# A change to a kernel

A Trainium2 kernel in raw Bass. Each change is traced through the code before it is run; then its result is given, and at the end why.

## The inputs

From the reference program:

~~~python
kernel_name = 'mk_recurrent_d2_jaxref_r4_be57a7'
~~~

The reference program's inputs, by name, type and shape:

~~~text
L0_attn_x: float32 [2, 2048, 256]
L0_attn_Wq: float32 [256, 256]
L0_attn_Wk: float32 [256, 256]
L0_attn_Wv: float32 [256, 256]
L0_attn_Wo: float32 [256, 256]
L0_ffn_router_w: float32 [256, 8]
L0_ffn_w1: float32 [8, 256, 1024]
L0_ffn_w2: float32 [8, 1024, 256]
L1_attn_W_qkv: float32 [256, 3072]
L1_attn_W_out: float32 [1024, 256]
L1_ffn_Wr: float32 [8, 256]
L1_ffn_We: float32 [8, 256, 256]
~~~

## The kernel

This version passes the check below. Parts that the changes do not touch are left out, as marked.

~~~python
from contextlib import ExitStack
import concourse.bass as bass
from concourse import mybir
F32 = mybir.dt.float32
BF16 = mybir.dt.bfloat16
F32R = mybir.dt.float32r
U32 = mybir.dt.uint32
I32 = mybir.dt.int32
ALU = mybir.AluOpType
ACT = mybir.ActivationFunctionType
X = mybir.AxisListType.X
P = 128
B, S, D = 2, 2048, 256
T = B * S
NT = T // P
CH = 512
TC = CH // P
NC = T // CH
KD = D // P
E = 8
H = 16
EPS = 1e-5
NEG = -1e30
FAR = 1e30
HIGHEST = 3.0e38
HD = D // H
# ... lines 27 to 30 left out
GH = 4
# ... lines 32 to 36 left out
PARTS = ((0, 0), (0, 1), (1, 0))
DH = 64
J = H * DH
# ... lines 40 to 50 left out
class Chain:
    def __init__(self, eng, sem):
        self.eng, self.sem, self.base, self.k = eng, sem, 0, 0
    def link(self, ins):
        self.k += 1
        ins.then_inc(self.sem, 1)
        self.eng.wait_ge(self.sem, self.base + self.k)
# ... lines 58 to 60 left out
    def sb(self, name, shape, dt=F32):
        return self.ctx.enter_context(self.nc.sbuf_tensor(self.prefix + name, shape, dt))
# ... lines 63 to 66 left out
def build_constants(nc, keep):
    with ExitStack() as ctx:
        st = Stage(nc, ctx, "c_")
# ... lines 70 to 72 left out
        def _(pool):
            ch = Chain(pool, pool_step)
            ch.link(pool.memset(keep["identity"][:, :], 0.0))
            ch.link(pool.affine_select(out=keep["identity"][:, :], in_=keep["identity"][:, :], compare_op=ALU.not_equal,
                                       fill=1.0, base=0, pattern=[[-1, P]], channel_multiplier=1))
            ch.link(pool.tensor_copy(keep["identity16"][:, :], keep["identity"][:, :]))
            ch.link(pool.memset(keep["ones16"][:, :], 1.0))
            ch.link(pool.affine_select(out=keep["before16"][:, :], in_=keep["ones16"][:, :], compare_op=ALU.is_gt,
                                       fill=0.0, base=0, pattern=[[1, P]], channel_multiplier=-1))
            ch.link(pool.memset(keep["zero16"][:, :], 0.0))
            ch.link(pool.affine_select(out=keep["mask_qk"][:, :], in_=keep["zero16"][:, :], compare_op=ALU.is_ge,
                                       fill=NEG, base=0, pattern=[[-1, P]], channel_multiplier=1))
            ch.link(pool.iota(keep["expert"][:, :, :], pattern=[[1, E], [0, NT]], base=0, channel_multiplier=0,
                              allow_small_or_imprecise_dtypes=True))
            ch.link(pool.iota(keep["expert8"][:, :, :], pattern=[[1, E], [0, NT]], base=E, channel_multiplier=0,
                              allow_small_or_imprecise_dtypes=True))
            for name, span in (("running0", NT), ("running1", NT // B)):
# ... lines 90 to 92 left out
def first_max(vec, ch, keep, logits, out_max, equal, first, onehot):
    ch.link(vec.tensor_reduce(out_max, logits.rearrange("p e t -> p t e"), X, ALU.max))
    ch.link(vec.tensor_tensor(equal, logits, out_max.unsqueeze(1).to_broadcast([P, E, NT]), ALU.is_equal))
    ch.link(vec.scalar_tensor_tensor(out=equal, in0=equal, scalar=-float(E), in1=keep["expert8"][:, :, :],
                                     op0=ALU.mult, op1=ALU.add))
    ch.link(vec.tensor_reduce(first, equal.rearrange("p e t -> p t e"), X, ALU.min))
    ch.link(vec.tensor_tensor(onehot, keep["expert"][:, :, :], first.unsqueeze(1).to_broadcast([P, E, NT]), ALU.is_equal))
def places(vec, ch, keep, running, tile_before, tile_total, total, scanned, place):
# ... lines 101 to 104 left out
    ch.link(vec.tensor_tensor(scanned, scanned, total, ALU.subtract))
# ... lines 106 to 119 left out
def low_part(eng, low, src, high):
    return eng.tensor_tensor(low, src, high.bitcast(F32), ALU.subtract)
# ... lines 122 to 125 left out
    for _ in range(3):
        ch.link(vec.scalar_tensor_tensor(out=half, in0=out, scalar=-0.5, in1=out, op0=ALU.mult, op1=ALU.mult))
        ch.link(vec.tensor_tensor(half, half, value, ALU.mult))
        ch.link(vec.scalar_tensor_tensor(out=out, in0=half, scalar=1.5, in1=out, op0=ALU.add, op1=ALU.mult))
ROOT_STEPS = 12
NORM_STEPS = ROOT_STEPS + 3
def layer_norm(vec, ch, src, dst, stats, mv, var, half, rstd, spare, before_write):
    for t in range(TC):
        ins = vec.bn_stats(stats[:, t, :], src[:, t, :])
# ... lines 135 to 137 left out
        ins = vec.bn_aggr(mv[:, t, :], stats[:, t, :])
# ... lines 139 to 142 left out
    for t in range(TC):
        ins = vec.tensor_scalar(dst[:, t, :], src[:, t, :], mv[:, t, 0:1], rstd[:, t:t + 1], ALU.subtract, ALU.mult)
    return ins
def stage_project(nc, io, keep, dram, early):
    with ExitStack() as ctx:
        st = Stage(nc, ctx, "p_")
# ... lines 149 to 165 left out
        pst = [st.ps(f"pst{k}", [P, CH]) for k in range(KD)]
# ... lines 167 to 192 left out
        def _(sp):
# ... lines 194 to 198 left out
            for n, name in enumerate(("wq", "wk")):
# ... lines 200 to 221 left out
            for c in range(NC - 4, NC):
# ... lines 223 to 225 left out
                if c == NC // B + 1:
                    for u in range(2):
                        for m in range(4):
                            sp.wait_ge(parts_stored[u][m], 16 * NC // B // 2)
                        sp.wait_ge(v_stored[u], 16 * NC // B // 2)
# ... lines 231 to 236 left out
        def _(vec):
            vec.memset(keep["zero"][:, :], 0.0)
            ch = Chain(vec, dve_step)
            def split_weights():
                vec.wait_ge(weights_landed, 64)
                for n, (hi, lo, src) in enumerate(((wqk_r[0][:, :, :, :], wqk_r[1][:, :, :, :], wqk[:, :, :, :]),
# ... lines 243 to 246 left out
            def normalise(c, n, u):
# ... lines 248 to 251 left out
                ch.base, ch.k = NORM_STEPS * c, 0
                layer_norm(vec, ch, xin[:, u, :, :], xn[:, u, :, :], stats[:, u, :, :], mv[:, u, :, :], var[:, u, :],
                           half[:, u, :], rstd[:, u, :], spare[:, :], before_write).then_inc(xn_ready, 1)
            def front(c, n, u):
                vec.wait_ge(high_ready, c + 1)
                wait(vec, v_ready, TC * ago(c))
                for k in range(KD):
                    ins = vec.tensor_tensor(xnt[u][1][:, k, :], pst[k][:, :], xnt[u][0][:, k, :].bitcast(F32), ALU.subtract)
# ... lines 260 to 262 left out
            def back(c, n, u):
                def rest_of(m):
                    wait(vec, parts_ready, 4 * (c - 1) + m + 1)
                    vec.wait_ge(first_part, 4 * c + m + 1)
                    vec.scalar_tensor_tensor(out=rest[:, m, :], in0=psq[m][:, :], scalar=HD ** -0.5 if m < 2 else 1.0,
                                             in1=parts[:, u, m, 0, :], op0=ALU.mult, op1=ALU.subtract).then_inc(rest_ready, 1)
                def third(m):
                    vec.wait_ge(second_part, 4 * c + m + 1)
                    vec.tensor_tensor(parts[:, u, m, 2, :], rest[:, m, :], parts[:, u, m, 1, :], ALU.subtract
# ... lines 272 to 280 left out
        def _(act):
            def front(c, n, u):
                act.wait_ge(turned, c + 1)
                wait(act, v_ready, TC * ago(c))
                act.copy(xnt[u][0][:, 0, :], pst[0][:, :])
                act.copy(xnt[u][0][:, 1, :], pst[1][:, :]).then_inc(high_ready, 1)
            def back(c, n, u):
                def first(m):
# ... lines 289 to 292 left out
                def second(m):
                    act.wait_ge(rest_ready, 4 * c + m + 1)
                    act.copy(parts[:, u, m, 1, :], rest[:, m, :]).then_inc(second_part, 1)
                def take_v(t):
# ... lines 297 to 299 left out
                    act.copy(vout[:, u, t, :], psv[t % 2][:, 0:D])
                    act.copy(logits[:, :, bass.ds(c * TC + t, 1)].rearrange("p e t -> p (e t)"),
                             psv[t % 2][:, D:D + E]).then_inc(v_copied, 1)
                for m in range(4):
                    first(m)
# ... lines 305 to 310 left out
        def _(pe):
            def product(bank, stationary, moving):
                pairs = [(k, a, b) for k in range(KD) for a, b in ((0, 0), (1, 0), (0, 1))]
                for n, (k, a, b) in enumerate(pairs):
                    ins = pe.matmul(bank, stationary(a, k), moving(b, k), start=(n == 0), stop=(n == len(pairs) - 1))
                return ins
            def front(c, n, u):
                pe.wait_ge(xn_ready, c + 1)
                wait(pe, xnt_ready, c)
                for t in range(TC):
                    for k in range(KD):
                        ins = pe.transpose(pst[k][:, t * P:(t + 1) * P], xn[:, u, t, k * P:(k + 1) * P],
# ... lines 323 to 343 left out
def attention_plan():
# ... lines 345 to 359 left out
    for g in range(GROUPS):
        for n, u in enumerate(maxima):
# ... lines 362 to 368 left out
        at = done / total
# ... lines 370 to 387 left out
    for n, (g, c, j) in enumerate(pairs):
# ... lines 389 to 409 left out
RING = 3
def load_group(eng, dram, qa, kb, rows, g, qk_signal, v_signal):
    first, u = (g // 2) * GH * HD, g % 2
    for r, part in enumerate(PARTS_K):
        eng.dma_start(kb[u][r * HD:(r + 1) * HD, :, :],
                      dram["qk_parts"][1, part, first:first + GH * HD, u * S:(u + 1) * S]
                      .rearrange("(h d) n -> d h n", d=HD)).then_inc(qk_signal, 16)
    for r, part in enumerate(PARTS_Q):
        for h in range(GH):
            eng.dma_start(qa[u][r * HD:(r + 1) * HD, :, h, :],
                          dram["qk_parts"][0, part, first + h * HD:first + (h + 1) * HD, u * S:(u + 1) * S]
                          .rearrange("d (c n) -> d c n", n=CH)).then_inc(qk_signal, 16)
    eng.dma_start(rows[u][:, :, :], dram["v"][u * S:(u + 1) * S, first:first + GH * HD].rearrange("(j p) d -> p j d", p=P)
                  ).then_inc(v_signal, 16)
PARTS_Q, PARTS_K = (0, 0, 1, 1, 0, 2), (0, 1, 0, 1, 2, 0)
class EarlyGroup:
    def __init__(self, nc, ctx):
        st = Stage(nc, ctx, "g_")
# ... lines 428 to 431 left out
        self.logits = st.sb("logits", [P, E, NT])
        self.qk_landed, self.v_landed = st.sem("qk_landed"), st.sem("v_landed")
        self.set_up = st.sem("set_up")
def stage_attention(nc, io, keep, dram, early):
# ... lines 436 to 442 left out
    with ExitStack() as ctx:
        st = Stage(nc, ctx, "a_")
# ... lines 445 to 448 left out
        probs = st.sb("probs", [P, 4, 2, CH])
# ... lines 450 to 454 left out
        sums = st.sb("sums", [P, CH])
# ... lines 456 to 458 left out
        top = st.sb("top", [P, NT])
        first = st.sb("first", [P, NT])
        big = {n: st.sb("r_" + n, [P, E, NT]) for n in ("equal", "onehot", "shifted", "expd", "scanned", "place")}
        onehot16 = st.sb("onehot16", [P, E, NT], BF16)
        counts = st.sb("counts", [P, 2, E, NT])
        small = st.sb("small", [P, 5, NT])
        ring = [st.ps(f"ring{k}", [P, CH]) for k in range(RING)]
        pss = [st.ps(f"pss{k}", [P, 2, CH]) for k in range(2)]
# ... lines 467 to 482 left out
        def _(pool):
# ... lines 484 to 495 left out
            for k in range(n):
                pool.dma_start(table[:, k * CH:(k + 1) * CH], keep["zero"][:, :]).then_inc(cleared, 16)
            idx = 0
            for s, r in plan:
                if s[0] == "S" and s[2:] == (QC - 1, 0, 0):
# ... lines 501 to 503 left out
                    if g in SCATTER_AT:
                        pool.wait_ge(cleared, 16 * n)
                        pool.wait_ge(slots_ready, 1)
                        for t in range(SCATTER_AT.index(g), NT, len(SCATTER_AT)):
# ... lines 508 to 511 left out
                if s[0] == "S" and s[4] % 2 == 1:
                    _, g, c, j, h = s
                    if j >= TC * c:
                        lo = (j - TC * c) * P
                        seen = probs[:, idx % 4, :, lo:lo + P]
                        pool.wait_ge(exp_done, idx + 1)
                        pool.affine_select(out=seen, in_=seen, compare_op=ALU.is_ge, fill=0.0, base=0,
                                           pattern=[[0, 2], [1, P]], channel_multiplier=-1).then_inc(future_cleared, 1)
                    idx += 1
            pool.wait_ge(scattered, 16 * NT)
# ... lines 522 to 544 left out
        def _(pe):
            def a_step(s, r):
                _, g, h, i, k = s
                keys = min(CH, (i + 1) * P - k * CH)
                diagonal = k == i // TC
                u, bank = g % 2, ring[r % RING]
                wait(pe, ring_taken, r + 1 - RING)
                ins = pe.matmul(bank[:, 0:keys], qa[u][0:QR, i // TC, h, (i % TC) * P:(i % TC + 1) * P],
                                kb[u][0:QR, h, k * CH:k * CH + keys], start=True, stop=not diagonal)
                if diagonal:
                    ins = pe.matmul(bank[:, keys - P:keys], keep["identity16"][:, :], keep["mask_qk"][:, :],
# ... lines 556 to 560 left out
            for s, r in plan:
# ... lines 562 to 573 left out
                elif s == ("RT", ROUTE_COUNT):
# ... lines 575 to 577 left out
                    pe.matmul(ring[r % RING][:, 0:E * NT], keep["before16"][:, :], oh, start=True, stop=True)
                    pe.matmul(ring[r % RING][:, E * NT:2 * E * NT], keep["ones16"][:, :], oh, start=True, stop=True
                              ).then_inc(ring_full, 1)
                elif s[0] == "S":
# ... lines 582 to 594 left out
                    ins = pe.matmul(pss[idx % 2][:, e, lo:CH], kb[u][0:MR, h, j * P:(j + 1) * P],
# ... lines 596 to 599 left out
                elif s[0] == "PV":
# ... lines 601 to 611 left out
                    for h in range(GH):
                        ins = pe.matmul(acc[32 * h:32 * h + 32, lo:CH], vg[u][:, j, h, :],
                                        probs[:, 2 * (pv % 2) + h // 2, h % 2, lo:CH],
# ... lines 615 to 627 left out
        def _(act):
# ... lines 629 to 636 left out
            for s, r in plan:
# ... lines 638 to 642 left out
                elif s[0] == "S" and s[4] % 2 == 1:
# ... lines 644 to 647 left out
                    act.activation(probs[:, idx % 4, :, lo:CH], pss[idx % 2][:, :, lo:CH], ACT.Exp).then_inc(exp_done, 1)
# ... lines 649 to 651 left out
                elif s[0] == "COPY":
# ... lines 653 to 655 left out
                    act.copy(sums[:, :], acc[:, :]).then_inc(sums_copied, 1)
# ... lines 657 to 661 left out
        def _(vec):
# ... lines 663 to 665 left out
            den, kept, chosen, clipped, slot = (small[:, k, :] for k in range(5))
            by_tile, flat = "p e t -> p t e", "p e t -> p (e t)"
            def spread(ap):
                return ap.unsqueeze(1).to_broadcast([P, E, NT])
            def route(n, r):
# ... lines 671 to 677 left out
                elif n == 3:
                    ch.link(vec.tensor_reduce(first[:, :], equal.rearrange(by_tile), X, ALU.min))
                elif n == 4:
                    ch.link(vec.tensor_tensor(onehot, keep["expert"][:, :, :], spread(first[:, :]), ALU.is_equal))
                elif n == 5:
                    vec.tensor_copy(onehot16[:, :, :], onehot).then_inc(onehot_ready, 1)
                    vec.tensor_tensor(shifted, L, spread(top[:, :]), ALU.subtract).then_inc(shifted_ready, 1)
# ... lines 685 to 692 left out
                elif n == 8:
                    ch.link(vec.tensor_tensor(scanned, scanned, total, ALU.subtract))
# ... lines 695 to 711 left out
                elif n == 17:
                    ch.link(vec.scalar_tensor_tensor(out=slot, in0=first[:, :], scalar=float(CAP0), in1=clipped,
                                                     op0=ALU.mult, op1=ALU.add))
                elif n == 18:
                    ch.link(vec.tensor_copy(keep["slot_get"][:, :], slot))
                elif n == 19:
                    ch.link(vec.scalar_tensor_tensor(out=clipped, in0=kept, scalar=-SKIP, in1=slot,
# ... lines 719 to 723 left out
            for s, r in plan:
                bank = ring[r % RING]
                if s[0] == "A":
                    _, g, h, i, k = s
                    keys = min(CH, (i + 1) * P - k * CH)
                    vec.wait_ge(ring_full, r + 1)
                    vec.tensor_reduce(best[:, i // TC, h * TC + i % TC, k:k + 1], bank[:, 0:keys], X, ALU.max
                                      ).then_inc(ring_taken, 1)
                elif s[0] == "M":
# ... lines 733 to 736 left out
                    ch.link(vec.tensor_tensor(neg_rest[:, :], neg[:, :], neg_parts[:, 0, :], ALU.subtract))
                    ch.link(vec.tensor_copy(neg_parts[:, 1, :], neg_rest[:, :]))
                    vec.tensor_tensor(neg_parts[:, 2, :], neg_rest[:, :], neg_parts[:, 1, :], ALU.subtract
                                      ).then_inc(m_split, 1)
                elif s[0] == "MT":
# ... lines 742 to 744 left out
                    vec.tensor_copy(neg_rows[:, c % 2, :], bank[0:3 * GH * TC, 0:P // 2].bitcast(BF16)).then_inc(ring_taken, 1)
                elif s[0] == "RT":
                    route(s[1], r)
                elif s[0] == "O":
                    _, g, c = s
                    vec.wait_ge(ring_full, r + 1)
                    t4 = bank[:, :].rearrange("p (t h x) -> p t h x", t=TC, h=GH)
# ... lines 752 to 756 left out
def stage_experts(nc, io, keep, dram):
    ST = CAP0 // P
    PIECES = 2 * KD
    with ExitStack() as ctx:
        st = Stage(nc, ctx, "e_")
# ... lines 762 to 770 left out
        pst = [st.ps(f"pst{k}", [P, CAP0]) for k in range(KD)]
# ... lines 772 to 788 left out
        def weight_piece(u, m):
            if m < KD:
                return w1[u][:, m, :], w1_r[u][0][:, m, :], w1_r[u][1][:, m, :]
            some = slice((m - KD) * FT // KD, (m - KD + 1) * FT // KD)
            return w2[u][:, some, :], w2_r[u][0][:, some, :], w2_r[u][1][:, some, :]
        def low_piece(eng, e, u, m, ready):
            src, high, low = weight_piece(u, m)
            eng.wait_ge(w_high, PIECES * e + m + 1)
            eng.tensor_tensor(low, src, high.bitcast(F32), ALU.subtract).then_inc(ready, 1)
# ... lines 798 to 821 left out
        def _(pe):
            def turn(e, u, landed_count):
                pe.wait_ge(landed[u], landed_count)
                wait(pe, rows_ready, e)
                for t in range(ST):
                    for k in range(KD):
                        ins = pe.transpose(pst[k][:, t * P:(t + 1) * P], rows[:, u, t, k * P:(k + 1) * P],
# ... lines 829 to 831 left out
            for e, u, i, last in experts(pe):
# ... lines 833 to 837 left out
                for f in range(FT):
                    wait(pe, gelu_ready, FT * e + f - 3)
                    pairs = [(k, a, b) for k in range(KD) for a, b in PARTS]
                    for n, (k, a, b) in enumerate(pairs):
# ... lines 842 to 846 left out
                for t in range(ST):
                    wait(pe, y_taken, ST * e + t - 1)
                    for f in range(FT):
                        if t == 0:
                            pe.wait_ge(hidden_ready, FT * e + f + 1)
                        for a, b in PARTS:
                            ins = pe.matmul(psy[t % 2][:, :], hidden[u][a][:, f, t * P:(t + 1) * P], w2_r[u][b][:, f, :],
                                            start=(f == 0 and (a, b) == PARTS[0]),
                                            stop=(f == FT - 1 and (a, b) == PARTS[-1]))
                    ins.then_inc(y_ready, 1)
        @block.scalar
        def _(act):
            def high_piece(u, m):
                src, high, _ = weight_piece(u, m)
                act.copy(high, src).then_inc(w_high, 1)
            def high_rows(e, u):
                act.wait_ge(turned, e + 1)
                wait(act, h_ready, FT * (e - 1))
                act.copy(rows_r[u][0][:, 0, :], pst[0][:, :])
                act.copy(rows_r[u][0][:, 1, :], pst[1][:, :]).then_inc(turn_high, 1)
# ... lines 867 to 869 left out
            for e, u, i, last in experts(act):
                for f in range(FT):
# ... lines 872 to 877 left out
                    act.copy(hidden[u][0][:, f, :], gelu[:, f % 4, :]).then_inc(h_high, 1)
# ... lines 879 to 888 left out
        def _(vec):
            def low_rows(e, u):
                vec.wait_ge(turn_high, e + 1)
                for k in range(KD):
                    ins = vec.tensor_tensor(rows_r[u][1][:, k, :], pst[k][:, :], rows_r[u][0][:, k, :].bitcast(F32),
                                            ALU.subtract)
# ... lines 895 to 898 left out
            for e, u, i, last in experts(vec):
                for f in range(FT):
                    vec.wait_ge(h_high, FT * e + f + 1)
                    vec.tensor_tensor(hidden[u][1][:, f, :], gelu[:, f % 4, :], hidden[u][0][:, f, :].bitcast(F32),
                                      ALU.subtract).then_inc(hidden_ready, 1)
# ... lines 904 to 910 left out
def stage_join(nc, io, keep, dram):
    with ExitStack() as ctx:
        st = Stage(nc, ctx, "j_")
# ... lines 914 to 929 left out
        logits = st.sb("logits", [P, E, NT])
        names3 = ("equal", "onehot0", "onehot1", "both", "masked", "total", "scanned", "place", "fits")
        big = {n: st.sb("r_" + n, [P, E, NT]) for n in names3}
        both16 = st.sb("both16", [P, E, NT], BF16)
        small = {n: st.sb("s_" + n, [P, NT]) for n in ("top0", "top1", "first0", "first1", "gap", "ratio", "den", "w0", "w1")}
        pst = [st.ps(f"pst{k}", [P, CH]) for k in range(KD)]
        psx = [st.ps(f"psx{k}", [P, CH]) for k in range(KD)]
        pss = [st.ps(f"pss{k}", [P, 2, D]) for k in range(2)]
        psl = st.ps("psl", [P, TC, E])
        psc = st.ps("psc", [P, 2, E * NT])
        EARLY = 6
        piece = st.sb("piece", [P, EARLY, J])
        pieces = []
        for k in range(KD):
            for n in range(3):
                at = slice(n * J, (n + 1) * J)
                pieces.append((io["w_qkv"][k * P:(k + 1) * P, at], *(keep["wqkv"][r][:, k, at] for r in range(2))))
            for n in range(E * D // J):
                es = slice(n * J // D, (n + 1) * J // D)
# ... lines 949 to 972 left out
        def _(sp):
# ... lines 974 to 983 left out
            def load_piece(m):
                into = piece[:, m % EARLY, :]
                if len(pieces[m][0].shape) == 3:
                    into = into.rearrange("p (e d) -> p e d", d=D)
                if m >= EARLY:
                    sp.wait_ge(piece_ready, m - EARLY + 1)
                sp.dma_start(into, pieces[m][0]).then_inc(piece_landed[m % EARLY], 16)
# ... lines 991 to 1025 left out
        def _(pe):
# ... lines 1027 to 1035 left out
            def front(c, n, u):
                pe.wait_ge(in_landed[u], 32 * (n + 1))
                wait(pe, ot_ready, c)
                for t in range(TC):
                    for k in range(KD):
                        ins = pe.transpose(pst[k][:, t * P:(t + 1) * P], oin[:, u, t, k * P:(k + 1) * P],
# ... lines 1042 to 1047 left out
                for t in range(TC):
                    for k in range(KD):
                        ins = pe.matmul(pss[t // 2][:, t % 2, :], ot[:, u, k, t * P:(t + 1) * P], wo[:, k, :],
# ... lines 1051 to 1068 left out
        def _(act):
            def high_piece(m):
                act.wait_ge(piece_landed[m % EARLY], 16 * (m // EARLY + 1))
                act.copy(pieces[m][1], piece[:, m % EARLY, :]).then_inc(piece_high, 1)
            def take_logits(c):
                act.wait_ge(l_ready, c + 1)
                act.copy(logits[:, :, bass.ds(c * TC, TC)].rearrange("p e t -> p t e"), psl[:, :, :]).then_inc(l_taken, 1)
            def front(c, n, u):
                act.wait_ge(o_turned, c + 1)
                wait(act, s_ready, ago(c))
                act.copy(ot[:, u, 0, :], pst[0][:, :])
                act.copy(ot[:, u, 1, :], pst[1][:, :]).then_inc(ot_ready, 1)
# ... lines 1081 to 1088 left out
            def back(c, n, u):
                act.wait_ge(x_turned, c + 1)
                wait(act, xnt_stored[u], 16 * n)
                act.copy(xnt[:, u, 0, :], psx[0][:, :])
                act.copy(xnt[:, u, 1, :], psx[1][:, :]).then_inc(xnt_ready, 1)
# ... lines 1094 to 1105 left out
        def _(vec):
            ch = Chain(vec, dve_step)
            def front(c, n, u):
                ch.base, ch.k = NORM_STEPS * c, 0
# ... lines 1110 to 1112 left out
                for k in range(2):
                    ins = vec.tensor_tensor(silu[:, u, 2 * k:2 * k + 2, :], pss[k][:, :, :], silu[:, u, 2 * k:2 * k + 2, :],
# ... lines 1115 to 1124 left out
            ch.base, ch.k = NORM_STEPS * NC, 0
# ... lines 1126 to 1131 left out
            ch.link(vec.tensor_tensor(b["both"], b["onehot0"], b["onehot1"], ALU.add))
            vec.tensor_copy(both16[:, :, :], b["both"]).then_inc(onehot_ready, 1)
            vec.tensor_tensor(s["gap"], s["top1"], s["top0"], ALU.subtract).then_inc(gap_ready, 1)
# ... lines 1135 to 1141 left out
            for w, oh in (("w0", "onehot0"), ("w1", "onehot1")):
                ch.link(vec.tensor_tensor(b[oh], b[oh], s[w].unsqueeze(1).to_broadcast([P, E, NT]), ALU.mult))
            ch.link(vec.tensor_tensor(b["both"], b["onehot0"], b["onehot1"], ALU.add))
            ch.link(vec.tensor_tensor(keep["coef"][:, :, :].rearrange("p t e -> p e t"), b["both"], b["fits"], ALU.mult))
PAIRS = H // 2
def window_steps():
# ... lines 1148 to 1151 left out
    for p in range(PAIRS):
# ... lines 1153 to 1164 left out
    if s[0] == "W":
        return "act"
    if s[0] == "E":
        return "dve"
    if s[0] == "T":
        return "act"
    return "dve"
class Uses:
    def __init__(self, kinds, ahead, steps):
        self.kinds = kinds
        self.ahead = ahead
        self.every = [s for s in steps if s[0] in kinds]
        assert len(ahead) % 2 == 0 and len(self.every) % 2 == 0
    def emptied(self, who, t):
        return sum(emptier(s) == who for s in self.ahead) + t * sum(emptier(s) == who for s in self.every)
    def filled(self, t):
        return len(self.ahead) + t * len(self.every)
    def within(self, order, n, who=None):
        mine = [s for s in order if s[0] in self.kinds][:n]
        return len([s for s in mine if who is None or emptier(s) == who])
    def index(self, order, step):
        return [s for s in order if s[0] in self.kinds].index(step)
def stage_windows(nc, io, keep, dram, out):
    steps = window_steps()
    ending_steps = [s for s in steps if s[0] != "X"]
    last_steps = [s for s in ending_steps if s[0] not in ("W", "QR", "KR", "R")]
    work = Uses(("W", "E"), [("W", n) for n in range(6)], steps)
    turns = Uses(("T", "R"), [("R", n) for n in range(4)], steps)
    with ExitStack() as ctx:
# ... lines 1194 to 1200 stand in the diff
        raw = st.sb("raw", [P, 2, J])
# ... lines 1202 to 1209 stand in the diff
        probs = st.sb("probs", [P, 4, 2, 2 * P])
        pt = st.sb("pt", [P, 2, 4, P])
        ot = st.sb("ot", [P, PAIRS, P])
        y = st.sb("y", [P, D])
        sig = st.sb("sig", [P, D])
        res = st.sb("res", [P, 2, D])
        psw = [st.ps(f"psw{k}", [P, CH]) for k in range(2)]
        pss = [st.ps(f"pss{k}", [P, 2, 2 * P]) for k in range(2)]
        pst = [st.ps(f"pst{k}", [P, 4, P]) for k in range(2)]
        pso = st.ps("pso", [P, 4, P])
        psy = st.ps("psy", [P, D])
        pool_set = st.sem("pool_set")
        x_high, x_ready, turn_high = st.sem("x_high"), st.sem("x_ready"), st.sem("turn_high")
        rope_landed = [st.sem(f"rope_landed{u}") for u in range(2)]
        xt_landed = [st.sem(f"xt_landed{u}") for u in range(2)]
        x1_landed = [st.sem(f"x1_landed{u}") for u in range(2)]
        work_ready, s_ready, t_ready = st.sem("work_ready"), st.sem("s_ready"), st.sem("t_ready")
        work_taken = {w: st.sem("work_taken_" + w) for w in ("act", "dve")}
        turn_taken = {w: st.sem("turn_taken_" + w) for w in ("act", "dve")}
        top_ready, exp_ready, inv_ready, p_ready = (st.sem("top_ready"), st.sem("exp_ready"), st.sem("inv_ready"),
                                                    st.sem("p_ready"))
        pv_done, ot_ready, y_ready, out_ready = st.sem("pv_done"), st.sem("ot_ready"), st.sem("y_ready"), st.sem("out_ready")
        q_rotated, k_rotated = st.sem("q_rotated"), st.sem("k_rotated")
        sig_ready, res_step = st.sem("sig_ready"), st.sem("res_step")
        stored = [st.sem(f"stored{u}") for u in range(2)]
        dve_step, pool_step = st.sem("dve_step"), st.sem("pool_step")
        keys_cleared = st.sem("keys_cleared")
        block = ctx.enter_context(nc.Block())
        out_rows = out.rearrange("b s d -> (b s) d")
        def tiles(eng):
# ... lines 1240 to 1247 stand in the diff
        def rotary(eng, r, n, table):
            src = raw[:, r, :]
            cos, sin, minus_sin = (rope[:, table, k, :] for k in range(3))
            if n < 2:
                return eng.tensor_tensor(heads(crossed[:, r, :])[:, :, n, :], heads(src)[:, :, 1 - n, :],
                                         (minus_sin, sin)[n].unsqueeze(1).to_broadcast(wide), ALU.mult)
            half = slice((n % 2) * J // 2, (n % 2 + 1) * J // 2)
            if n < 4:
                return eng.tensor_tensor(rot[:, r, half].rearrange("p (h x) -> p h x", x=DH // 2),
                                         src[:, half].rearrange("p (h x) -> p h x", x=DH // 2),
                                         cos.unsqueeze(1).to_broadcast([P, H, DH // 2]), ALU.mult)
            return eng.tensor_tensor(rot[:, r, half], rot[:, r, half], crossed[:, r, half], ALU.add)
        @block.sync
        def _(sp):
            def load_x(at, u):
                sp.dma_start(xnt[:, u, :, :], dram["xnt1"][:, :, bass.ds(at, P)].rearrange("k p n -> p k n")
                             ).then_inc(xt_landed[u], 16)
            def load_rope(at, u):
                sp.dma_start(rope[:, u, :, :], io["rope"][bass.ds(at, P), :, :]).then_inc(rope_landed[u], 16)
            for u in range(2):
                load_x(u * P, u)
                load_rope(u * P, u)
            for t, u, i, order in tiles(sp):
                at = snap(sp, t * P)
                if not (isinstance(t, int) and t >= NT - 2):
                    ahead = snap(sp, (t + 2) * P)
                    sp.wait_ge(x_ready, t + 1)
                    load_x(ahead, u)
                    sp.wait_ge(q_rotated, t + 1)
                    sp.wait_ge(k_rotated, t + 1)
                    load_rope(ahead, u)
                sp.wait_ge(out_ready, t + 1)
                sp.dma_start(out_rows[bass.ds(at, P), :], res[:, u, :]).then_inc(stored[u], 16)
            for u in range(2):
                sp.wait_ge(stored[u], 16 * (NT // 2))
        @block.gpsimd
        def _(pool):
            ch = Chain(pool, pool_step)
            def low_rows(tile, u):
                pool.wait_ge(x_high, tile + 1)
                pool.tensor_tensor(xr[1][:, u, :, :], xnt[:, u, :, :], xr[0][:, u, :, :].bitcast(F32), ALU.subtract
                                   ).then_inc(x_ready, 1)
            def rotate(n, t, taken, table, landed):
                if n == 0:
                    pool.wait_ge(rope_landed[table], landed)
                    wait(pool, work_taken["act"], taken)
                    wait(pool, t_ready, turns.filled(t))
                    wait(pool, k_rotated, t + 1)
                ins = rotary(pool, 1, n, table)
                if n < 5:
                    ch.link(ins)
# ... lines 1299 to 1310 stand in the diff
            for n in range(6):
                rotate(n, -1, 4, 0, 16)
            start = ch.k
            for t, u, i, order in tiles(pool):
                ch.base, ch.k = start + t * 5, 0
                for s in order:
                    if s[0] == "N":
                        p = s[1]
                        wait(pool, inv_ready, PAIRS * t + p + 1)
                        pool.tensor_tensor(probs[:, p % 4, :, :], probs[:, p % 4, :, :],
                                           inv[:, :, p:p + 1].to_broadcast([P, 2, 2 * P]), ALU.mult).then_inc(p_ready, 1)
                    elif s[0] == "KR":
                        rotate(s[1], t, work.emptied("act", t) + 4, 1 - u, 16 * (i + 1 + u))
                    elif s[0] == "X":
                        low_rows(t + 2, u)
        @block.tensor
        def _(pe):
            def bank_free(use, taken, order, t, n):
                if n < 2:
                    for who in ("act", "dve"):
                        wait(pe, taken[who], use.emptied(who, t))
                else:
                    before = [s for s in order if s[0] in use.kinds][n - 2]
                    who = emptier(before)
                    wait(pe, taken[who], use.emptied(who, t) + use.within(order, n - 1, who))
            def widths(bank, src, moving):
                pairs = [(k, a, b) for k in range(KD) for a, b in PARTS]
                for m, (k, a, b) in enumerate(pairs):
                    ins = pe.matmul(psw[bank][:, :], xr[a][:, src, k, :], moving(b, k),
                                    start=(m == 0), stop=(m == len(pairs) - 1))
                return ins
            def project(n, bank, src):
                widths(bank, src, lambda r, k: wqkv[r][:, k, n * CH:(n + 1) * CH]).then_inc(work_ready, 1)
            def turn(n, bank, tile):
                pe.wait_ge(q_rotated if n < 2 else k_rotated, tile + 1)
                for j in range(4):
                    pair = 4 * (n % 2) + j
                    ins = pe.transpose(pst[bank][:, j, :], rot[:, n // 2, pair * P:(pair + 1) * P], keep["identity"][:, :])
                ins.then_inc(t_ready, 1)
            pe.wait_ge(x_ready, 1)
            for n in range(6):
                wait(pe, work_taken["act"], n - 1)
                project(n, n % 2, 0)
            for n in range(4):
                if n >= 2:
                    pe.wait_ge(turn_taken["dve"], n - 1)
                turn(n, n % 2, 0)
            pe.wait_ge(pool_set, 1)
            for t, u, i, order in tiles(pe):
                w = r = 0
                for s in order:
                    if s[0] == "S":
                        p = s[1]
                        if p == 0:
# ... lines 1365 to 1375 stand in the diff
                        if s[1] == 0:
                            pe.wait_ge(x_ready, t + 2)
                        project(s[1], w % 2, 1 - u)
                        w += 1
                    elif s[0] == "E":
                        bank_free(work, work_taken, order, t, w)
                        widths(w % 2, u, lambda r, k: we[r][:, k, 2 * s[1]:2 * s[1] + 2, :]).then_inc(work_ready, 1)
                        w += 1
                    elif s[0] == "T":
                        p = s[1]
# ... lines 1386 to 1393 stand in the diff
                    elif s[0] == "R":
                        bank_free(turns, turn_taken, order, t, r)
                        turn(s[1], r % 2, t + 1)
                        r += 1
                    elif s[0] == "PV":
                        p = s[1]
                        n = turns.index(order, ("T", p))
                        who = emptier(("T", p))
                        wait(pe, turn_taken[who], turns.emptied(who, t) + turns.within(order, n + 1, who))
                        if p == 0:
                            pe.wait_ge(work_taken["act"], work.emptied("act", t))
# ... lines 1405 to 1415 stand in the diff
                        for p in range(PAIRS):
                            if p % 4 == 0:
                                wait(pe, ot_ready, 2 * t + p // 4 + 1)
                            ins = pe.matmul(psy[:, :], ot[:, p, :], wout[:, p, :], start=(p == 0), stop=(p == PAIRS - 1))
                        ins.then_inc(y_ready, 1)
        @block.scalar
        def _(act):
            def take_work(n, t, filled, bank):
                act.wait_ge(work_ready, filled)
                half = slice((n % 2) * CH, (n % 2 + 1) * CH)
                if n < 4:
                    wait(act, (q_rotated, k_rotated)[n // 2], t + 1)
                    into = raw[:, n // 2, half]
                else:
                    wait(act, pv_done, PAIRS * t)
                    into = v[(t + 1) % 3][:, half]
                act.activation(into, psw[bank][:, :], ACT.Copy, scale=-DH ** -0.5 if n < 2 else 1.0
                               ).then_inc(work_taken["act"], 1)
            def high_turned(n, t, filled, bank, into):
# ... lines 1435 to 1446 stand in the diff
                act.copy(xr[0][:, u, :, :], xnt[:, u, :, :]).then_inc(x_high, 1)
            for u in range(2):
                high_rows(u, u, 16)
            for n in range(6):
                take_work(n, -1, n + 1, n % 2)
            act.wait_ge(keys_cleared, 1)
            for n in range(4):
                high_turned(n, -1, n + 1, n % 2, 0)
            act.wait_ge(pool_set, 1)
            for t, u, i, order in tiles(act):
                wait(act, out_ready, t - 1)
                act.dma_start(x1[:, u, :], dram["x1"][bass.ds(t * P, P), :]).then_inc(x1_landed[u], 16)
                w = r = 0
                for s in order:
                    if s[0] == "S":
                        p = s[1]
                        if p == 0:
                            wait(act, inv_ready, PAIRS * t)
                        act.wait_ge(top_ready, PAIRS * t + p + 1)
                        wait(act, t_ready, turns.filled(t) + (turns.index(order, ("T", p - 4)) + 1 if p >= 4 else 0))
                        for e in range(2):
                            ins = act.activation(probs[:, p % 4, e, :], pss[p % 2][:, e, :], ACT.Exp, bias=top[:, e, p:p + 1],
                                                 scale=-1.0, accum_out=rows[:, e, p:p + 1])
                        ins.then_inc(exp_ready, 1)
                    elif s[0] == "W":
                        take_work(s[1], t, work.filled(t) + w + 1, w % 2)
                        w += 1
                    elif s[0] == "E":
                        w += 1
                    elif s[0] in ("T", "R"):
                        if s[0] == "T":
                            wait(act, t_ready, turns.filled(t) + r + 1)
                            wait(act, pv_done, PAIRS * t + max(s[1] - 1, 0))
                            act.copy(pt[:, s[1] % 2, :, :], pst[r % 2][:, :, :]).then_inc(turn_taken["act"], 1)
                        elif s[0] == "R":
                            high_turned(s[1], t, turns.filled(t) + r + 1, r % 2, 1 - u)
                        r += 1
                    elif s[0] == "X":
                        act.wait_ge(work_ready, work.filled(t + 1))
                        high_rows(t + 2, u, 16 * (i + 2))
                    elif s[0] == "PV" and s[1] % 4 == 3:
                        half = s[1] // 4
                        wait(act, pv_done, PAIRS * t + s[1] + 1)
                        if half == 0:
                            wait(act, y_ready, t)
                        act.copy(ot[:, 4 * half:4 * half + 4, :], pso[:, :, :]).then_inc(ot_ready, 1)
                    elif s[0] == "G":
                        act.wait_ge(work_taken["dve"], work.emptied("dve", t + 1))
                        wait(act, out_ready, t)
                        act.activation(sig[:, :], y[:, :], ACT.Exp, scale=-1.0).then_inc(sig_ready, 1)
# ... lines 1497 to 1506 stand in the diff
            def rotate(n, t, taken, table, landed):
                if n == 0:
                    vec.wait_ge(rope_landed[table], landed)
                    wait(vec, work_taken["act"], taken)
                    wait(vec, t_ready, turns.filled(t))
                    wait(vec, q_rotated, t + 1)
                ins = rotary(vec, 0, n, table)
                if n < 5:
                    ch.link(ins)
                else:
                    ins.then_inc(q_rotated, 1)
# ... lines 1518 to 1530 stand in the diff
            for n in range(4):
                low_turned(n, -1, n + 1, n % 2, 0)
            start = ch.k
            per_tile = 5 + 4 + 3
            for t, u, i, order in tiles(vec):
                ch.base, ch.k = start + t * per_tile, 0
                w = r = 0
                for s in order:
                    if s[0] == "S":
                        p = s[1]
                        vec.wait_ge(s_ready, PAIRS * t + p + 1)
                        for e in range(2):
                            scores = pss[p % 2][:, e, :]
                            ins = vec.tensor_tensor_reduce(out=scores, in0=scores, in1=mask_of(t), scale=1.0, scalar=HIGHEST,
                                                           op0=ALU.add, op1=ALU.min, accum_out=top[:, e, p:p + 1])
                        ins.then_inc(top_ready, 1)
                    elif s[0] == "N":
                        p = s[1]
                        if p == 0:
                            wait(vec, p_ready, PAIRS * t)
                        wait(vec, exp_ready, PAIRS * t + p + 1)
                        vec.reciprocal(inv[:, :, p], rows[:, :, p]).then_inc(inv_ready, 1)
                    elif s[0] == "QR":
                        rotate(s[1], t, work.emptied("act", t) + 2, 1 - u, 16 * (i + 1 + u))
                    elif s[0] == "W":
                        w += 1
                    elif s[0] == "E":
                        n = s[1]
# ... lines 1559 to 1591 left out
def make_program(nc, io, out, upto=7):
# ... lines 1593 to 1601 left out
    with ExitStack() as ctx:
        st = Stage(nc, ctx)
        keep = {
# ... lines 1605 to 1610 left out
            "expert": st.sb("expert", [P, E, NT]),
            "expert8": st.sb("expert8", [P, E, NT]),
            "running0": st.sb("running0", [P, E, NT]),
            "running1": st.sb("running1", [P, E, NT]),
            "gate": st.sb("gate", [P, NT]),
            "slot_get": st.sb("slot_get", [P, NT], U32),
            "slot_put": st.sb("slot_put", [P, NT], U32),
            "zero": st.sb("zero", [P, CH]),
            "coef": st.sb("coef", [P, NT, E]),
        }
        build_constants(nc, keep)
        with ExitStack() as front:
            keep["xn_all"] = Stage(nc, front).sb("xn_all", [P, NT, D])
# ... lines 1624 to 1631 left out
        keep["wout"] = st.sb("wout", [P, PAIRS, D])
# ... lines 1633 to 1637 left out
def declare(nc, inputs):
# ... lines 1639 to 1653 left out
    out = nc.dram_tensor("out_0", [B, S, D], F32, kind="ExternalOutput").ap()
    return named, io, out
def tables():
    import numpy as np
    inv_freq = (1.0 / np.power(np.float32(10000.0), np.arange(0, DH, 2, dtype=np.float32) / np.float32(DH))).astype(np.float32)
# ... lines 1659 to 1669 left out
~~~

## The check

Each version is built for the chip and then run in the instruction-level simulator with its race detector on. The run must end, and the outputs must be finite and agree with the reference within bounds. A version can fail by a data race, a semaphore race, a deadlock, NaN or inf, wrong values, a read of memory that it has not written, or a refusal by the build. The simulator fills memory that was never written with NaN and refuses most reads of bytes that still belong to an earlier tile.

## Change 1, to the kernel above

~~~diff
--- before.py
+++ after.py
@@ -1194,7 +1194,7 @@
         st = Stage(nc, ctx, "w_")
         wqkv, we, wout = keep["wqkv"], keep["we"], keep["wout"]
         rope = st.sb("rope", [P, 2, 3, DH // 2])
-        masks = st.sb("masks", [P, 2, 2, P])
+        masks = st.sb("masks", [P, 4, P])
         xnt = st.sb("xnt", [P, 2, KD, P])
         xr = [st.sb(f"xr{r}", [P, 2, KD, P], F32R) for r in range(2)]
         x1 = st.sb("x1", [P, 2, D])
@@ -1202,8 +1202,9 @@
         rot = st.sb("rot", [P, 2, J])
         crossed = st.sb("crossed", [P, 2, J])
         v = [st.sb(f"v{k}", [P, J]) for k in range(3)]
-        kd = [[st.sb(f"kd{u}_{r}", [P, PAIRS, 2, P], F32R) for r in range(2)] for u in range(2)]
-        qt = [st.sb(f"qt{r}", [P, PAIRS, P], F32R) for r in range(2)]
+        qs = st.sb("qs", [P, PAIRS, 2, P], F32R)
+        ks = st.sb("ks", [P, PAIRS, 2, 2, P], F32R)
+        kl = st.sb("kl", [P, PAIRS, 2, 2, P], F32R)
         top = st.sb("top", [P, 2, PAIRS])
         rows = st.sb("rows", [P, 2, PAIRS])
         inv = st.sb("inv", [P, 2, PAIRS])
@@ -1240,8 +1241,8 @@
             for t in range(NT):
                 yield t, t % 2, t // 2, steps if t < NT - 2 else (ending_steps, last_steps)[t % 2]
         def mask_of(t):
-            first = t % (NT // B) == 0
-            return masks[:, 0 if first else 1, :, :].rearrange("p r k -> p (r k)")
+            first = 2 if t % (NT // B) == 0 else t % 2
+            return masks[:, first:first + 2, :].rearrange("p r k -> p (r k)")
         def heads(ap):
             return ap.rearrange("p (h s x) -> p h s x", s=2, x=DH // 2)
         wide = [P, H, DH // 2]
@@ -1299,12 +1300,13 @@
                 else:
                     ins.then_inc(k_rotated, 1)
             low_rows(0, 0)
-            ch.link(pool.memset(masks[:, :, :, :], 0.0))
-            ch.link(pool.affine_select(out=masks[:, :, 1, :], in_=masks[:, :, 1, :], compare_op=ALU.is_ge, fill=FAR, base=0,
-                                       pattern=[[0, 2], [-1, P]], channel_multiplier=1))
-            ch.link(pool.affine_select(out=masks[:, 1, 0, :], in_=masks[:, 1, 0, :], compare_op=ALU.is_ge, fill=FAR, base=0,
+            ch.link(pool.memset(masks[:, 0:3, :], 0.0))
+            for own in (0, 2):
+                ch.link(pool.affine_select(out=masks[:, own, :], in_=masks[:, own, :], compare_op=ALU.is_ge, fill=FAR, base=0,
+                                           pattern=[[-1, P]], channel_multiplier=1))
+            ch.link(pool.affine_select(out=masks[:, 1, :], in_=masks[:, 1, :], compare_op=ALU.is_ge, fill=FAR, base=0,
                                        pattern=[[1, P]], channel_multiplier=-1))
-            ch.link(pool.memset(masks[:, 0, 0, :], FAR))
+            ch.link(pool.memset(masks[:, 3, :], FAR))
             pool.memset(v[2][:, :], 0.0).then_inc(pool_set, 1)
             low_rows(1, 1)
             pool.wait_ge(pool_set, 1)
@@ -1365,11 +1367,9 @@
                             for who in ("act", "dve"):
                                 wait(pe, turn_taken[who], turns.emptied(who, t))
                         wait(pe, exp_ready, PAIRS * t + max(p - 1, 0))
-                        for role, keys in enumerate((kd[1 - u], kd[u])):
-                            scores = pss[p % 2][:, :, role * P:(role + 1) * P]
-                            for a, b in PARTS:
-                                ins = pe.matmul(scores, qt[a][:, p, :], keys[b][:, p, :, :], start=(a, b) == PARTS[0],
-                                                stop=(a, b) == PARTS[-1])
+                        for e in range(2):
+                            pe.matmul(pss[p % 2][:, e, :], qs[:, p, e, :], ks[:, p, e, :, :], start=True, stop=False)
+                            ins = pe.matmul(pss[p % 2][:, e, :], qs[:, p, e, :], kl[:, p, e, :, :], start=False, stop=True)
                         ins.then_inc(s_ready, 1)
                     elif s[0] == "W":
                         bank_free(work, work_taken, order, t, w)
@@ -1386,8 +1386,8 @@
                         wait(pe, p_ready, PAIRS * t + p + 1)
                         bank_free(turns, turn_taken, order, t, r)
                         for e in range(2):
-                            for role in range(2):
-                                ins = pe.transpose(pst[r % 2][:, 2 * e + role, :], probs[:, p % 4, e, role * P:(role + 1) * P],
+                            for slot in range(2):
+                                ins = pe.transpose(pst[r % 2][:, 2 * e + slot, :], probs[:, p % 4, e, slot * P:(slot + 1) * P],
                                                    keep["identity"][:, :])
                         ins.then_inc(t_ready, 1)
                         r += 1
@@ -1405,11 +1405,12 @@
                             wait(pe, ot_ready, 2 * t)
                         if p == 4:
                             wait(pe, ot_ready, 2 * t + 1)
-                        for role in range(2):
+                        for slot in range(2):
+                            values = v[(t if slot == u else t - 1) % 3]
                             for e in range(2):
                                 h = 2 * p + e
-                                ins = pe.matmul(pso[e * DH:(e + 1) * DH, p % 4, :], v[(t + 2 + role) % 3][:, h * DH:(h + 1) * DH],
-                                                pt[:, p % 2, 2 * e + role, :], start=(role == 0), stop=(role == 1))
+                                ins = pe.matmul(pso[e * DH:(e + 1) * DH, p % 4, :], values[:, h * DH:(h + 1) * DH],
+                                                pt[:, p % 2, 2 * e + slot, :], start=(slot == 0), stop=(slot == 1))
                         ins.then_inc(pv_done, 1)
                     elif s[0] == "OUT":
                         wait(pe, out_ready, t)
@@ -1435,12 +1436,13 @@
                 wait(act, t_ready, filled)
                 wait(act, s_ready, PAIRS * (t + 1))
                 four = slice(4 * (n % 2), 4 * (n % 2) + 4)
-                if n < 2:
-                    ins = act.copy(qt[0][:, four, :], pst[bank][:, :, :])
-                else:
-                    for e in range(2):
-                        head = slice(e * DH, (e + 1) * DH)
-                        ins = act.copy(kd[into][0][head, four, e, :], pst[bank][head, :, :])
+                heads2 = [slice(e * DH, (e + 1) * DH) for e in range(2)]
+                for e in range(2):
+                    if n < 2:
+                        ins = act.copy(qs[heads2[e], four, e, :], pst[bank][heads2[e], :, :])
+                    else:
+                        act.copy(ks[heads2[1 - e], four, e, into, :], pst[bank][heads2[e], :, :])
+                        ins = act.copy(ks[heads2[e], four, e, into, :], pst[bank][heads2[e], :, :])
                 ins.then_inc(turn_high, 1)
             def high_rows(tile, u, landed):
                 act.wait_ge(xt_landed[u], landed)
@@ -1497,10 +1499,10 @@
         @block.vector
         def _(vec):
             ch = Chain(vec, dve_step)
-            for u in range(2):
-                for r in range(2):
-                    for two in range(0, PAIRS, 2):
-                        ins = vec.tensor_copy(kd[u][r][:, two:two + 2, :, :], keep["zero"][:, :])
+            for two in range(0, PAIRS, 2):
+                vec.tensor_copy(ks[:, two:two + 2, :, 1, :], keep["zero"][:, :])
+            for one in range(PAIRS):
+                ins = vec.tensor_copy(kl[:, one, :, :, :], keep["zero"][:, :])
             ins.then_inc(keys_cleared, 1)
             vec.wait_ge(keys_cleared, 1)
             vec.wait_ge(pool_set, 1)
@@ -1518,13 +1520,14 @@
             def low_turned(n, t, count, bank, into):
                 wait(vec, turn_high, count)
                 four = slice(4 * (n % 2), 4 * (n % 2) + 4)
-                if n < 2:
-                    ins = vec.tensor_tensor(qt[1][:, four, :], pst[bank][:, :, :], qt[0][:, four, :].bitcast(F32), ALU.subtract)
-                else:
-                    for e in range(2):
-                        head = slice(e * DH, (e + 1) * DH)
-                        ins = vec.tensor_tensor(kd[into][1][head, four, e, :], pst[bank][head, :, :],
-                                                kd[into][0][head, four, e, :].bitcast(F32), ALU.subtract)
+                for e in range(2):
+                    head, other = slice(e * DH, (e + 1) * DH), slice((1 - e) * DH, (2 - e) * DH)
+                    if n < 2:
+                        ins = vec.tensor_tensor(qs[other, four, e, :], pst[bank][head, :, :],
+                                                qs[head, four, e, :].bitcast(F32), ALU.subtract)
+                    else:
+                        ins = vec.tensor_tensor(kl[head, four, e, into, :], pst[bank][head, :, :],
+                                                ks[head, four, e, into, :].bitcast(F32), ALU.subtract)
                 ins.then_inc(turn_taken["dve"], 1)
             for n in range(6):
                 rotate(n, -1, 2, 0, 16)
~~~

### Trace

1. The hunks, in order.
- `masks` goes from [P,2,2,P] to [P,4,P].
- `kd` (four [P,8,2,128]) and `qt` (two [P,8,128]) give way to `qs` [P,8,2,128], `ks` and `kl` [P,8,2,2,128].
- `mask_of` picks a pair of adjacent mask blocks.
- Pool's mask construction gains one chain link.
- The S matmuls drop from six to four per pair, in `pss`.
- T relabels `role` as `slot` in `pst`.
- PV picks `values` by slot parity.
- `high_turned` writes `qs`/`ks`, `low_turned` writes `qs`/`kl`, some across partition halves.
- The clearing loop on Vector covers `ks` slot 1 and all of `kl`.

2. Space. Old: 4 × 8192 + 2 × 4096 = 40960 bytes per partition. New: 8192 + 16384 + 16384 = 40960. `masks` stays 4 × 128 × 4 = 2048. No growth.

3. Mask blocks. Block 0 and block 2 keep 0 where row − column ≥ 0 and take FAR elsewhere (own tile, causal). Block 1 keeps 0 where column − row ≥ 0 (previous tile). Block 3 is FAR. All four are written: 0 to 2 by `pool.memset(masks[:, 0:3, :], 0.0)`, 3 by its own memset. For t=0, `first`=2 gives (own, FAR); t=1 gives blocks 1 and 2, (previous, own); t=2 gives blocks 0 and 1, (own, previous); t=16 gives (own, FAR); t=31 gives (previous, own). These fit only if slot t%2 holds the tile's own keys, which step 4 tests. NT // B = 16 is even, so a first tile always has its own keys in slot 0.

4. Which slot holds which tile? The prologue calls `high_turned(n, -1, n + 1, n % 2, 0)`, so tile 0 lands in slot 0. In the loop the argument is `1 - u`, so tile t+1 lands in its own parity slot. At t=1 slot 0 is tile 0 and slot 1 is tile 1, matching (previous, own). The loop's call to `low_turned` stands in lines left out; the printed prologue call on Vector uses the same final argument 0.

5. Chain counts on Pool. The links in construction are now 1 + 2 + 1 + 1 = 5 instead of 4. Does a fixed count break? `start = ch.k` is taken after the six prologue rotations, and `ch.base = start + t * 5` uses it, so the extra link is absorbed. Each link waits on its predecessor, so the select on block 1 follows the memset. The final memset carries `pool_set`, and Vector waits on it before it reads a mask.

6. Algebra of the stacked operands. `pst[bank]` holds head 2p on partitions 0–63 and head 2p+1 on 64–127. For e=0, `qs[0:64, p, 0]` is high q (ACT) and `qs[64:128, p, 0]` is low q (Vector writes `other`). `ks[:, p, 0, slot]` has high k on both halves: `heads2[1 - e]` and `heads2[e]` both take `pst[bank][heads2[e]]`. The first matmul therefore sums qh·kh + ql·kh. `kl` has low k on `head` and zeros on the other half, so the second adds qh·kl. That equals PARTS (0,0), (0,1), (1,0). For e=1 the halves swap on all three buffers alike.

7. Is every byte written before its first read? `qs` is not cleared, but n=0 and 1 cover pairs 0–3 and 4–7, both e, both halves. `ks` slot 0 is written for both halves by n=2 and 3. Slot 1, read at t=0, is zeroed by `vec.tensor_copy(ks[:, two:two + 2, :, 1, :], keep["zero"][:, :])` for two = 0, 2, 4, 6. `kl` is zeroed for all eight `one`. The unused halves of `kl` are never written again, so they stay zero and multiply finite values. At t=16 slot 1 holds tile 15's finite keys and FAR removes them.

8. Shapes. Each clearing copy moves 2 × 2 × 128 = 512 elements from a [P,512] source. The old copy had a contiguous destination of the same four-dimensional shape; the `ks` one is strided (steps 512, 256, 1). Would the builder want matching dims? The Trainium skill does not say; counts agree, and the old shapes differed too. The destination has three free dims, which an operand can express. This stays a small open risk.

9. Legality of the shifted writes. `act.copy(ks[heads2[1 - e], four, e, into, :], pst[bank][heads2[e], :, :])` reads from partition 64 and writes at 0, or the reverse. Dim 0 steps one row in each operand. The Vector subtract takes one PSUM input and one SBUF input, both starting at `head`; the Trainium skill's Vector page puts the hang on two SBUF inputs in different quadrants and allows at most one PSUM tensor input, and neither is broken. The differing output quadrant only makes it held.

10. Order around clearing. ACT executes `act.wait_ge(keys_cleared, 1)` before its first `high_turned`. The signal rides on the last of twelve copies on Vector's FIFO queue. `ks` is cleared first and `kl` last, so the signal covers the ACT-written buffer as well. Vector itself waits on the same semaphore before `low_turned` overwrites `kl`.

11. Order between ACT, Vector and PE. ACT waits `t_ready` and `s_ready` at PAIRS*(t+1) before writing tile t+1. At t=5 that is 48, so all eight S steps of tile 5 have finished reading `qs` and slot 0 (tile 4). Vector waits `turn_high`, raised on ACT's last copy of the group, so the high part is there to read. ACT and Vector write disjoint halves of `qs`, and groups n and n+1 use different `four`. PE at p == 0 waits `turn_taken` of both engines, and Vector's count follows ACT's, so `ks` is covered. ACT's next overwrite is ordered behind Vector's reads through PE.

12. PSUM in S. `pss[k]` is 2 × 256 × 4 = 2048 bytes, one bank. For e=0: start=True writes columns 0–255, then start=False adds. For e=1: start=True clears the bank's bits, but e=0's group is already closed and its data remain, as the Trainium skill's PSUM page describes. Output [P,256] and moving [P,2,128] both count 256, at most 512. The last matmul carries `s_ready`; the bank is reused behind `exp_ready`, unchanged.

13. T and PV. T writes `2 * e + slot`, and PV reads the same index. Values: t=0 uses slot 0 → v[0], slot 1 → v[2], which Pool zeroed; t=1 uses slot 0 → v[0], slot 1 → v[1]; t=31 uses v[0] and v[1], tiles 30 and 31. The same two buffers are live as before, while ACT fills v[(t+1)%3]. start at slot 0 and stop at slot 1 hold for each e, in separate quadrants.

14. Weighing. No fault was found in order, indices, masks, initialisation or space. The riskiest new access is PE's read of all 128 partitions of `kl` and of slot 1 of `ks`, closed by the two loops of clearing copies and PE's wait on `turn_taken` at p == 0. The residual doubt is builder acceptance of the strided clear against a flat source and of the half-shifted copies. The forecast is a pass.

Verdict before the run: it passes the check (chance of passing: 87 in 100).

### Result

The version passed the check.

## Why change 1 passed

A near version failed with a data race:

~~~text
PsumBankConflict: PSUM bank conflict (core 0): PE WRITE(w_pss0) and the earlier PE WRITE(w_pss0) both use PSUM bank 2, partitions 0-31, and nothing orders them: the earlier instruction is PE instruction #6490 and engine PE is only synchronized with PE instructions through #6488. PSUM collision: two Tensor Engine matmuls from different row tiles (stationary operands at SBUF partitions 0 and 64, tiling mode 64x128) write the same PSUM bank quadrant (partitions 0-127 and 0-127) without ordering. The PE array runs different row tiles of one tiling mode concurrently; on trn2 this is NRT error 1004 (PSUM_COLLISION) at 4 or more fp32 columns per matmul and silently wrong sums at 1-2 columns.
[cut]
~~~

From that version to this one:

~~~diff
--- before.py
+++ after.py
@@ -1205,5 +1205,5 @@
         qs = st.sb("qs", [P, PAIRS, 2, P], F32R)
         ks = st.sb("ks", [P, PAIRS, 2, 2, P], F32R)
-        kl = st.sb("kl", [P, PAIRS, 2, P], F32R)
+        kl = st.sb("kl", [P, PAIRS, 2, 2, P], F32R)
         top = st.sb("top", [P, 2, PAIRS])
         rows = st.sb("rows", [P, 2, PAIRS])
@@ -1369,7 +1369,6 @@
                         wait(pe, exp_ready, PAIRS * t + max(p - 1, 0))
                         for e in range(2):
-                            head = slice(e * DH, (e + 1) * DH)
                             pe.matmul(pss[p % 2][:, e, :], qs[:, p, e, :], ks[:, p, e, :, :], start=True, stop=False)
-                            ins = pe.matmul(pss[p % 2][:, e, :], qs[head, p, e, :], kl[head, p, :, :], start=False, stop=True)
+                            ins = pe.matmul(pss[p % 2][:, e, :], qs[:, p, e, :], kl[:, p, e, :, :], start=False, stop=True)
                         ins.then_inc(s_ready, 1)
                     elif s[0] == "W":
@@ -1503,6 +1502,6 @@
             for two in range(0, PAIRS, 2):
                 vec.tensor_copy(ks[:, two:two + 2, :, 1, :], keep["zero"][:, :])
-            for four in range(0, PAIRS, 4):
-                ins = vec.tensor_copy(kl[:, four:four + 4, 1, :], keep["zero"][:, :])
+            for one in range(PAIRS):
+                ins = vec.tensor_copy(kl[:, one, :, :, :], keep["zero"][:, :])
             ins.then_inc(keys_cleared, 1)
             vec.wait_ge(keys_cleared, 1)
@@ -1528,5 +1527,5 @@
                                                 qs[head, four, e, :].bitcast(F32), ALU.subtract)
                     else:
-                        ins = vec.tensor_tensor(kl[head, four, into, :], pst[bank][head, :, :],
+                        ins = vec.tensor_tensor(kl[head, four, e, into, :], pst[bank][head, :, :],
                                                 ks[head, four, e, into, :].bitcast(F32), ALU.subtract)
                 ins.then_inc(turn_taken["dve"], 1)
~~~

The most fragile place is the pair of low-part products in the S step. Both values of `e` write `pss[p % 2]`, one 2 KiB bank, on all 128 partitions, with no semaphore between them.

The near version read `qs[head, p, e, :]` against `kl[head, p, :, :]`. These are 64-row operands starting at partition 0 for `e`=0 and partition 64 for `e`=1, so two row tiles. The message reports this: tiling mode 64x128, stationary operands at partitions 0 and 64, bank 2 of `w_pss0`, the earlier write being #6490. The pair is likely the `e`=0 and `e`=1 low products of one `p`; the later id is not printed.

The deciding rule is in the Trainium skill's PSUM page and in the message: different row tiles of one tiling mode must not write one bank and quadrant unordered. Program order on the tensor engine does not cover that case.

Here `pe.matmul(pss[p % 2][:, e, :], qs[:, p, e, :], kl[:, p, e, :, :], start=False, stop=True)` contracts over all 128 partitions, so no second row tile exists. That needs a `kl` separate per `e` with a zero opposite half. `ins = vec.tensor_copy(kl[:, one, :, :, :], keep["zero"][:, :])` supplies the zeros, and `low_turned` writes only `head`, leaving them in place.

The trace in hindsight. One citation is wrong: step 9 credits the Vector page with the limit of one PSUM tensor input, which the PSUM page states. Steps 6, 7 and 14 decided it: the low product is right over 128 rows because the idle half of `kl` is zero, and step 14 named PE's full-partition read of `kl` as the riskiest access. The trace explained this only as algebra and initialisation. Step 12 counted bank bytes and accumulation flags but never asked about row tiles, the hazard that full-height operands avoid. Step 4 could not check the loop's `low_turned` argument, whose call is left out. The pass settles step 8's doubt about the strided clear and step 9's half-shifted copies for the build and simulator only; on a chip, not run.

To carry over. When matmul operands are cut to half the partitions, check whether their start partitions make different row tiles that write one PSUM bank and quadrant without ordering. If full-height operands with a zeroed half replace them, check who writes the zeros and that nothing overwrites them.
